# A change to a kernel

A Trainium2 kernel in raw Bass. Each change is traced through the code before it is run; then its result is given, and at the end why.

## The inputs

From the reference program:

~~~python
kernel_name = 'mk_xattn_ffn_d1_seqx_r8_0d5e2b'
~~~

The reference program's inputs, by name, type and shape:

~~~text
x: float32 [4, 256, 256]
ctx_512: float32 [4, 256, 64]
L0_xattn_W_k: float32 [64, 64]
L0_xattn_b_k: float32 [64]
L0_xattn_ln_gamma: float32 [256]
L0_xattn_ln_beta: float32 [256]
L0_ffn_router_w: float32 [32, 256]
L0_ffn_router_b: float32 [32]
L0_ffn_gate_w: float32 [32, 192, 256]
L0_ffn_up_w: float32 [32, 192, 256]
L0_ffn_down_w: float32 [32, 256, 192]
L0_ffn_shared_gate_w: float32 [192, 256]
L0_ffn_shared_up_w: float32 [192, 256]
L0_ffn_shared_down_w: float32 [256, 192]
~~~

## The kernel

This version passes the check below. Parts that the changes do not touch are left out, as marked.

~~~python
from contextlib import ExitStack
import concourse.bass as bass
from concourse import mybir
F32 = mybir.dt.float32
BF16 = mybir.dt.bfloat16
I32 = mybir.dt.int32
U32 = mybir.dt.uint32
ALU = mybir.AluOpType
ACT = mybir.ActivationFunctionType
AX = mybir.AxisListType
P = 128
B, S, H = 4, 256, 256
D = 64
NE, TOPK, I = 32, 4, 192
ROUTED_SCALE = 1.8
T = B * S
NT = T // P
TB = S // P
HALF = NT // 2
RSQRT_BITS = 0x5F3759DF
HC = H // P
GU = 2 * I
ROUTES = T * TOPK
PAIRS = NE // 2
PARTS = 4
PART_ROWS = P // PARTS
SPILL_PAIRS = 15
# ... lines 28 to 30 left out
TILES = NE + 2 * SPILL_PAIRS
SLOTS = 4
RING = 8
LEAD = 4
GROUP = 4
SHARED = NE
LATE = 24
# ... lines 38 to 48 stand in the diff
            return es.enter_context(nc.sbuf_tensor(name, shape, dt))
        def pb(name):
            return es.enter_context(nc.psum_tensor(name, [P, 512], F32))
        def sem(name):
# ... lines 53 to 59 stand in the diff
        W = HC * GU
        def space(room, first, end):
            at = [first]
            def take(parts, words, dt=F32):
                a = room[0:parts, at[0]:at[0] + words]
                at[0] += words
                assert at[0] <= end
                return a if dt == F32 else a.bitcast(dt)
            return take
        NC = NT * TOPK
        scratch = space(wgu, LATE * W, LAST * W)
# ... lines 71 to 74 left out
        outT = scratch(D, T)
        gam = scratch(D, S)
# ... lines 77 to 98 stand in the diff
        pre = spilled(P, 2 * (16 + NE)).rearrange("p (b e) -> p b e", b=2)
        base = spilled(P, NE)
        start_of = spilled(P, NC)
        place_i = spilled(P, 3 * NC, I32).rearrange("p (v n) -> p v n", v=3)
        place_f = spilled(P, 2 * NC).rearrange("p (v n) -> p v n", v=2)
        slot_e = spilled(P, 1)
        passed = spilled(P, NE)
        oh3 = oh.rearrange("p (n e) -> p n e", n=NC)
        oh4 = oh.rearrange("p (k c e) -> p k c e", k=NT, c=TOPK)
        prod4 = prod.rearrange("p (k c e) -> p k c e", k=NT, c=TOPK)
# ... lines 109 to 125 stand in the diff
        iota_f = sb("iota_f", [P, P])
# ... lines 127 to 133 stand in the diff
        rs_s = sb("rs_s", [P, NT])
        eps_x = sb("eps_x", [P, NT])
        eps_row = sb("eps_row", [P, 1])
        less_mean = sb("less_mean", [P, NT])
        sq_sum = sb("sq_sum", [P, 2, NT])
# ... lines 139 to 141 left out
        logits = sb("logits", [P, NT, NE])
# ... lines 143 to 149 left out
        idxf = sb("idxf", [P, NT, TOPK])
        idx = sb("idx", [P, TILES], I32)
# ... lines 152 to 157 stand in the diff
        sg = gate.rearrange("p (n i) -> p n i", n=2)
        h = sb("h", [P, 2 * I])
# ... lines 160 to 163 left out
        ps_x = [pb(f"ps_x{n}") for n in range(2)]
        ps_g = [pb(f"ps_g{n}") for n in range(2)]
        ps_h = [pb(f"ps_h{n}") for n in range(2)]
# ... lines 167 to 173 stand in the diff
        w_slot = [sem(f"w_slot{n}") for n in range(SLOTS)]
        dve_const, pool_const = sem("dve_const"), sem("pool_const")
        ctx_centred, kv_done, kv_copied, kvT_scaled = sem("ctx_centred"), sem("kv_done"), sem("kv_copied"), sem("kvT_scaled")
        oT_done, oT_copied = sem("oT_done"), sem("oT_copied")
        sim_done, sq_done, sim_read, z_ready, exp_done = sem("sim_done"), sem("sq_done"), sem("sim_read"), sem("z_ready"), sem("exp_done")
# ... lines 179 to 185 stand in the diff
        values_ready, eqr_ready, idx_done, idx_read = (
            sem(n) for n in ("values_ready", "eqr_ready", "idx_done", "idx_read"))
        spill_values, spill_eqr, spill_idx_done, spill_idx_read, spill_idx_ready = (
            sem(n) for n in ("spill_values", "spill_eqr", "spill_idx_done", "spill_idx_read",
                             "spill_idx_ready"))
        idx_ready, to_ready, spill_ready = sem("idx_ready"), sem("to_ready"), sem("spill_ready")
        dve_step, pool_step = sem("dve_step"), sem("pool_step")
        s_gu, s_silu, s_mul, s_hT, s_hTc, s_dn, s_sum = (
            sem(n) for n in ("s_gu", "s_silu", "s_mul", "s_hT", "s_hTc", "s_dn", "s_sum"))
        r_xT, r_xTc, r_gu, r_silu, r_mul, r_hT, r_hTc, r_dn, r_y = (
            sem(n) for n in ("r_xT", "r_xTc", "r_gu", "r_silu", "r_mul", "r_hT", "r_hTc", "r_dn", "r_y"))
# ... lines 197 to 200 left out
        def w_up(e, c):
            return wgu[:, (e * HC + c) * GU:(e * HC + c + 1) * GU]
        def w_up_all(e):
            return wgu[:, e * HC * GU:(e + 1) * HC * GU]
        def w_down0(e):
            return wda[:, e * H:(e + 1) * H]
        def w_down1(e):
            at = e % 2 * I1
            return wdb[at:at + I1, e // 2, :]
        def spill_slot(s):
            return (s + 1) % SLOTS
# ... lines 212 to 218 stand in the diff
        h_rest = [h[:, 2 * I0:2 * I0 + I1], h[:, 2 * I0 + I1:2 * I]]
# ... lines 220 to 226 stand in the diff
            return sim_bank(HALF + b)[:, S:S + TB * D]
# ... lines 228 to 231 left out
        def _(sp):
            xv = x.rearrange("(k p) h -> p k h", p=P)
            sp.dma_start(ctxT_s[0:D, :], ctxT).then_inc(ctx_in, 16)
            sp.dma_start(wkT_s[0:D, :], wkT).then_inc(ctx_in, 16)
            sp.dma_start(wkT_s[D:D + 1, :], bk).then_inc(ctx_in, 16)
            for n in range(2):
                sp.dma_start(xnT[:, :, n * 512:(n + 1) * 512], xT[:, :, n * 512:(n + 1) * 512]).then_inc(xT_in[n], 16)
                if n == 0:
                    sp.dma_start(gam, gamma.to_broadcast([D, S])).then_inc(affine_in, 16)
# ... lines 241 to 248 stand in the diff
                sp.dma_start(wgu[:, a * HC * GU:b * HC * GU], w_gu[:, a * HC * GU:b * HC * GU]).then_inc(done, 16)
# ... lines 250 to 256 stand in the diff
                load_group(g)
            rv = rows_d[1:T + 1, :].rearrange("(p k) h -> p k h", p=P)
            sp.dma_start(rows_d[0:1, :], x[0:1, :]).then_inc(rows_in, 16)
            for n in range(2):
                sp.wait_ge(x2_ready, 4 * n + 4)
# ... lines 262 to 275 stand in the diff
                    sp.wait_ge(r_dn, min(PARTS * (s + 2), 2 * SLOTS * 2))
                    if s == SLOTS - 1:
                        sp.wait_ge(spill_idx_done, 1)
                else:
                    sp.wait_ge(r_dn, NE + s - SLOTS + 1)
# ... lines 281 to 314 left out
        def _(pool):
# ... lines 316 to 320 left out
            g.affine_select(out=ident[:, :], in_=ident[:, :], compare_op=ALU.not_equal, fill=1.0,
                            base=0, pattern=[[-1, P]], channel_multiplier=1)
            g.affine_select(out=lower[:, :], in_=lower[:, :], compare_op=ALU.is_gt, fill=0.0,
                            base=0, pattern=[[1, P]], channel_multiplier=-1)
# ... lines 325 to 334 stand in the diff
                    pool.wait_ge(affine_in, 32)
                g.tensor_tensor(kvT[:, b, 1, :], kvT[:, b, 0, :], gam, ALU.mult).then_inc(kvT_scaled, 1)
            def gather(j):
                if j >= RING:
                    pool.wait_ge(r_xT, j - RING + 1)
                g.indirect_dma_start(xg[j % RING], None, rows_d, bass.IndirectOffsetOnAxis(ap=idx[:, j:j + 1], axis=0)).then_inc(
# ... lines 341 to 374 left out
        def _(act):
# ... lines 376 to 381 left out
            def copy_outT(b):
                act.wait_ge(oT_done, b + 1)
                a.activation(outT[:, b * S:(b + 1) * S], oT_bank(b), ACT.Copy).then_inc(oT_copied, 1)
            def square(k):
                act.wait_ge(sim_done, k + 1)
                a.activation(z2[:, k, :], sim_bank(k)[:, 0:S], ACT.Square, accum_out=sq_sum[:, 0, k:k + 1]).then_inc(sq_done, 1)
            def guess_sim(n):
# ... lines 389 to 392 left out
                a.activation(rs_s[:, cols], logs[:, 0, cols], ACT.Exp, scale=-0.5).then_inc(sim_guess, 1)
            def exponential(k):
                act.wait_ge(z_ready, k + 1)
                a.activation(z2[:, k, :], z2[:, k, :], ACT.Exp, bias=nmax[:, k:k + 1],
# ... lines 397 to 404 stand in the diff
                a.activation(logs[:, 1, cols], sq_sum[:, 1, cols], ACT.Ln, scale=1.0 / H, bias=eps_row[:, :]).then_inc(row_log, 1)
                act.wait_ge(row_log, n + 1)
                a.activation(rs[:, cols], logs[:, 1, cols], ACT.Exp, scale=-0.5).then_inc(row_guess, 1)
            def copy_xT(k):
# ... lines 409 to 485 stand in the diff
            def silu(m):
# ... lines 487 to 489 left out
                a.activation(gate[:, :], ps_g[m % 2][:, 0:2 * I], ACT.Silu).then_inc(m_silu, 1)
# ... lines 491 to 531 left out
        def _(pe):
# ... lines 533 to 540 left out
            def attend(b):
                if b % 2 == 0:
                    pe.wait_ge(xT_in[b // 2], 16)
                pe.wait_ge(kv_copied, 2 * b + 2)
                for c in range(TB):
                    k = TB * b + c
                    last = t.matmul(oT_bank(b), kv[:, k * D:(k + 1) * D], xnT[:, c, b * S:(b + 1) * S],
                                    start=(c == 0), stop=(c == TB - 1))
                last.then_inc(oT_done, 1)
            def similarity(b):
                pe.wait_ge(oT_copied, b + 1)
                pe.wait_ge(kvT_scaled, b + 1)
                for k in range(TB * b, TB * b + TB):
# ... lines 554 to 574 stand in the diff
            pe.wait_ge(pool_const, 1)
            warm(16)
            pe.wait_ge(ctx_in, 48)
            project(0)
            warm(2)
# ... lines 580 to 614 stand in the diff
                own = picked[:, n * HALF:(n + 1) * HALF, :]
# ... lines 616 to 622 left out
                if n == 1:
                    for k in range(NT):
                        last = t.matmul(ps_x[1][:, HALF * NE:(HALF + 1) * NE], ones[:, :], picked[:, k, :], start=(k == 0), stop=(k == NT - 1))
                last.then_inc(rank_done, 1)
            def make_lists():
# ... lines 628 to 686 stand in the diff
                    pe.wait_ge(r_xTc, j - 1)
                if j == 2 * LISTS_AFTER + 3:
                    pe.wait_ge(spill_idx_read, 1)
                for c in range(HC):
                    last = t.transpose(ps_x[j % 2][:, c * P:(c + 1) * P], xg[j % RING][:, c * P:(c + 1) * P], ident[:, :])
                last.then_inc(r_xT, 1)
            def up(m):
                n = m % 2
# ... lines 695 to 700 stand in the diff
                            t.matmul(bank[:, i * P:(i + 1) * P], w_up(2 * m + i, c)[:, at:at + I0], xgT[:, i, c, :],
# ... lines 702 to 721 left out
            def down(m):
                made = act_T[m % 2]
                pe.wait_ge(m_act, m + 1)
                for n in range(2):
                    j = 2 * m + n
# ... lines 727 to 733 stand in the diff
            def spill_down(q):
# ... lines 735 to 790 left out
        def _(dve):
# ... lines 792 to 796 left out
                return steps[0]
# ... lines 798 to 804 stand in the diff
                done[name] = step_of(ins)
            def after(name):
                dve.wait_ge(dve_step, done[name])
# ... lines 808 to 825 left out
                keep(("less_mean", n), v.tensor_scalar(less_mean[:, columns(n)], mv[:, columns(n), 0:1].rearrange("p k o -> p (k o)"),
                                                       -1.0, -1.0 / S, ALU.mult, ALU.add))
# ... lines 828 to 837 left out
            def sim_rsqrt(n):
                dve.wait_ge(sim_guess, n + 1)
                newton(0, n, rs_s[:, columns(n)])
            def scores(k):
                keep(("z", k), v.scalar_tensor_tensor(z2[:, k, :], sim_bank(k)[:, S:2 * S], rs_s[:, k:k + 1], bet, ALU.mult, ALU.add))
                dve.sem_inc(sim_read, 1)
            def highest(k):
                after(("z", k))
                v.tensor_reduce(nmax[:, k:k + 1], z2[:, k, :], AX.X, ALU.max, negate=True).then_inc(z_ready, 1)
            def inverse_sums(n):
# ... lines 848 to 861 stand in the diff
            def top_experts(k):
                after(("top", k))
                keep(("topi", k), v.max_index(topi[:, k, :], top[:, k, :], logits[:, k, :]))
            def one_hot(n):
                after(("topi", (n + 1) * HALF - 1))
                link(v.tensor_copy(idxf[:, columns(n), :], topi[:, columns(n), 0:TOPK]))
                half = slice(n * NC // 2, (n + 1) * NC // 2)
                v.tensor_tensor(oh3[:, half, :], iota_f[:, 0:NE].unsqueeze(1).to_broadcast([P, NC // 2, NE]),
                                idxf[:, columns(n), :].rearrange("p k c -> p (k c)").unsqueeze(2).to_broadcast([P, NC // 2, NE]),
# ... lines 871 to 880 stand in the diff
            centre_ctx(0)
            sum_ctx(2)
            centre_ctx(1)
            sum_ctx(3)
# ... lines 885 to 891 stand in the diff
            scores(0)
# ... lines 893 to 904 left out
            scores(6)
# ... lines 906 to 913 stand in the diff
            add_attention(3)
# ... lines 915 to 930 stand in the diff
                dve.wait_ge(oh_ready, n + 1)
# ... lines 932 to 940 stand in the diff
                keep(("prod", n), v.tensor_tensor(prod4[:, columns(n), :, :], oh4[:, columns(n), :, :],
# ... lines 942 to 944 left out
            def places(n):
                after(("prod", n))
                if n == 1:
                    after("total")
# ... lines 949 to 1014 stand in the diff
                link(v.tensor_scalar(over_i[:, :], over_i[:, :], 5, None, ALU.arith_shift_right))
# ... lines 1016 to 1039 left out
                link(v.tensor_copy(place_f[:, :, :], place_i[:, 1:3, :]))
            def spill_tiles():
# ... lines 1042 to 1061 stand in the diff
                dve.wait_ge(m_silu, m + 1)
                dve.wait_ge(m_up, m + 1)
                if m >= 2:
                    dve.wait_ge(r_dn, 2 * m - 2)
                v.tensor_tensor(act_T[m % 2], ps_h[m % 2][:, 0:2 * I], gate[:, :], ALU.mult).then_inc(m_act, 1)
# ... lines 1067 to 1098 left out
            spill_tiles()
# ... lines 1100 to 1106 stand in the diff
            spill_rows(8, 24)
# ... lines 1108 to 1146 left out
def kernel(x, ctx_512, L0_xattn_W_k, L0_xattn_b_k, L0_xattn_ln_gamma, L0_xattn_ln_beta, L0_ffn_router_w,
# ... lines 1148 to 1153 left out
        return np.concatenate([np.asarray(routed), np.asarray(shared)[None]], axis=0)
    gate_up = np.concatenate([all_experts(L0_ffn_gate_w, L0_ffn_shared_gate_w),
                              all_experts(L0_ffn_up_w, L0_ffn_shared_up_w)], axis=1)
    down = all_experts(L0_ffn_down_w, L0_ffn_shared_down_w)
    arrays = {
# ... lines 1159 to 1161 left out
        "wkT": np.asarray(L0_xattn_W_k).T,
# ... lines 1163 to 1171 stand in the diff
    arrays = {f"in_{n}": np.ascontiguousarray(a) for n, a in arrays.items()}
# ... lines 1173 to 1178 left out
~~~

## The check

Each version is built for the chip and then run in the instruction-level simulator with its race detector on. The run must end, and the outputs must be finite and agree with the reference within bounds. A version can fail by a data race, a semaphore race, a deadlock, NaN or inf, wrong values, a read of memory that it has not written, or a refusal by the build. The simulator fills memory that was never written with NaN and refuses most reads of bytes that still belong to an earlier tile. The race detector takes semaphore waits and drains, with what follows from them, as order. Queue order serves between TensorE's matmuls and transposes, except in the row-tile case below; on another engine it does not order a compute instruction's write after an earlier compute instruction's read, whatever the distance. It also counts as data races, when nothing orders them, two engines on one PSUM bank and 32-partition quadrant, reads included; two matmuls from different row tiles of one tiling mode into one bank and quadrant; and two Pool instructions in which different Q7 cores both read or both write the same 16 partitions, the cores being counted from each operand's start partition. A wait on an engine's compute instruction covers its earlier compute instructions. Most reads of SBUF or PSUM bytes last written under another tensor's name are refused, padding included.

## Change 1, to the kernel above

~~~diff
--- before.py
+++ after.py
@@ -38,11 +38,15 @@
 FIRST = TOPK
 CHUNKS = ((0, 1), (1, 2), (2, 4), (4, 6), (6, 7), (7, 8))
 BEFORE_ROWS = 4
+NEXT = 28
+FUSED = GU + NE
+SLOT_BITS, TOKEN_BITS = 18, 20
+FIRST_ROUTE = 64 * NT * TOPK
 I0, I1 = 128, 64
 BOTH = 2 * I0
 LN_EPS, SIM_EPS = 1e-5, 1e-6
 SIM_SCALE = float(H) ** -0.5
-def build(nc, x, xT, ctxT, wkT, bk, gamma, beta, routerT, router_b, w_gu, w_da, w_db, out):
+def build(nc, x, xT, ctxT, wkT, bk, gamma, beta, w_sh, router_b, w_gu, w_da, w_db, out):
     es = ExitStack()
     with es:
         def sb(name, shape, dt=F32):
@@ -53,7 +57,8 @@
             return es.enter_context(nc.semaphore(name))
         rows_d = nc.dram_tensor("rows_d", [T + 1, H], F32, kind="Internal").ap()
         y_d = nc.dram_tensor("y_d", [ROUTES + TILES * P, H], F32, kind="Internal").ap()
-        wgu = sb("wgu", [P, (NE + 1) * HC * GU])
+        wgu = sb("wgu", [P, NE * HC * GU])
+        wsh = sb("wsh", [P, HC, FUSED])
         wda = sb("wda", [P, (NE + 1) * H])
         wdb = sb("wdb", [P, PAIRS + 1, H])
         LAST = NE - 1
@@ -77,22 +82,23 @@
         bet = scratch(P, S)
         stats = scratch(P, NT * 6).rearrange("p (k s) -> p k s", k=NT)
         ctx_sum = scratch(D + 1, B)
-        scratch = space(wgu, LATE * W, LAST * W)
+        scratch = space(wgu, LATE * W, NEXT * W)
         twos = scratch(P, NC * NE // 4, BF16).rearrange("p (k c e) -> p k c e", k=NT, c=2)
         picked = scratch(P, NT * NE // 2, BF16).rearrange("p (k e) -> p k e", k=NT)
         prod = scratch(P, NC * NE)
-        lists = scratch(P, NC * NE, BF16)
-        eqr = scratch(P, NC * P // 2, BF16)
+        lists = scratch(P, NC * NE // 2, BF16)
+        eqr_first = scratch(P, NC * P // 4, BF16).rearrange("p (n r) -> p n r", n=NC // 2)
         held = space(wgu, LAST * W, NE * W)
         oh = held(P, NC * NE // 2, BF16)
         total = held(P, NE)
         place = held(P, NC)
         found = held(P, NE, I32)
         empty = held(P, NE)
+        token = held(P, NE, I32)
         spilled = space(wgu, 0, 4 * W)
         spill_prod = spilled(P, NC * NE)
         eqj = spilled(P, NC * NE // 2, BF16)
-        spill_list = spilled(P, NC * NE, BF16)
+        spill_list = spilled(P, NC * NE // 2, BF16)
         spilled = space(wda, 0, 2 * H)
         over_i = spilled(P, NE, I32)
         over_f = spilled(P, NE)
@@ -109,17 +115,15 @@
         prod3 = prod.rearrange("p (n e) -> p n e", n=NC)
         spill_prod3 = spill_prod.rearrange("p (n e) -> p n e", n=NC)
         eqj3 = eqj.rearrange("p (n j) -> p n j", n=NC)
-        lists4 = lists.rearrange("p (n v j) -> p n v j", n=NC, v=2)
-        spill_list4 = spill_list.rearrange("p (n v j) -> p n v j", n=NC, v=2)
-        eqr3 = eqr.rearrange("p (n r) -> p n r", n=NC)
+        lists3 = lists.rearrange("p (n j) -> p n j", n=NC)
+        spill_list3 = spill_list.rearrange("p (n j) -> p n j", n=NC)
         xres = sb("xres", [P, NT, H])
         xn = sb("xn", [P, NT, H])
         xnT = sb("xnT", [P, HC, T])
         z2 = xn
         spill_eqr3 = xnT.rearrange("p c t -> p (c t)").bitcast(BF16).rearrange("p (n r) -> p n r", n=NC)
-        rt_w = sb("rt_w", [P, HC, NE])
-        rt_b = sb("rt_b", [1, NE])
-        ones_row = sb("ones_row", [1, P])
+        eqr3 = [eqr_first[:, n, :] if n < NC // 2 else spill_eqr3[:, n, :] for n in range(NC)]
+        rt_b = sb("rt_b", [P, NE])
         ident = sb("ident", [P, P])
         lower = sb("lower", [P, P], BF16)
         ones = sb("ones", [P, P], BF16)
@@ -127,7 +131,7 @@
         iota_b = sb("iota_b", [P, P], BF16)
         pcol = sb("pcol", [P, 1])
         dummy = sb("dummy_row", [P, TILES])
-        route_no = sb("route_no", [P, NC], BF16)
+        weight_i = sb("weight_i", [P, 1], I32)
         wide = sb("wide", [P, 512], BF16)
         mv = sb("mv", [P, NT, 2])
         rs = sb("rs", [P, NT])
@@ -152,6 +156,7 @@
         to = sb("to", [P, TILES], I32)
         slot_ei = sb("slot_ei", [P, 1], I32)
         spills = sb("spills", [P, 1], I32)
+        token_weight = weight_i[:, :].bitcast(F32)
         xg = [xn[:, u, :] for u in range(RING)]
         xgT = sb("xgT", [P, 2, HC, P])
         gate = sb("gate", [P, 2 * I])
@@ -167,7 +172,7 @@
         ps_y = [pb(f"ps_y{n}") for n in range(2)]
         x_in = [sem(f"x_in{n}") for n in range(2)]
         xT_in = [sem(f"xT_in{n}") for n in range(2)]
-        ctx_in, affine_in, router_in = sem("ctx_in"), sem("affine_in"), sem("router_in")
+        ctx_in, affine_in, router_in, w_fused = sem("ctx_in"), sem("affine_in"), sem("router_in"), sem("w_fused")
         w_shared = sem("w_shared")
         w_group = [sem(f"w_group{n}") for n in range(LATE // GROUP)]
         w_pair = [sem(f"w_pair{n}") for n in range((NE - LATE) // 2)]
@@ -179,7 +184,7 @@
         sim_arg, sim_log, sim_guess, row_log, row_guess = (
             sem(n) for n in ("sim_arg", "sim_log", "sim_guess", "row_log", "row_guess"))
         xT_done, xT_copied = sem("xT_done"), sem("xT_copied")
-        x2_added, dev_done, x2_ready = sem("x2_added"), sem("dev_done"), sem("x2_ready")
+        x2_added, dev_done, rs_ready, x2_ready = sem("x2_added"), sem("dev_done"), sem("rs_ready"), sem("x2_ready")
         logit_done, logit_copied = sem("logit_done"), sem("logit_copied")
         top_ready, wexp_done, rows_in = sem("top_ready"), sem("wexp_done"), sem("rows_in")
         oh_ready, picked_ready, rank_done, rank_read = sem("oh_ready"), sem("picked_ready"), sem("rank_done"), sem("rank_read")
@@ -212,7 +217,10 @@
         def spill_down1(s, n):
             at = s % 2 * I1
             return wdb[at:at + I1, s // 2 % 2 * PARTS + n, :]
-        shared_h = [h[:, n * I:(n + 1) * I] for n in range(2)]
+        y_flat = y.rearrange("p a h -> p (a h)")
+        xgT_flat = xgT.rearrange("p a c t -> p (a c t)")
+        shared_h = ([y_flat[:, n * I:(n + 1) * I] for n in range(5)] + [xgT_flat[:, n * I:(n + 1) * I] for n in range(2)]
+                    + [h[:, 0:I]])
         shared_hT0 = [hT[:, 2 * n * P:(2 * n + 1) * P] for n in range(2)]
         shared_hT1 = [hT[0:I1, (2 * n + 1) * P:(2 * n + 2) * P] for n in range(2)]
         h_first = [h[:, 0:I0], h[:, I0:2 * I0]]
@@ -220,7 +228,9 @@
         hT_first = [hT[:, 0:P], hT[:, P:2 * P]]
         hT_rest = [hT[0:I1, 2 * P:3 * P], hT[I1:2 * I1, 2 * P:3 * P]]
         def sim_bank(k):
-            return (ps_g, ps_y, ps_x, ps_h)[k // 2][k % 2]
+            return (ps_x, ps_g, ps_h, ps_y)[k // 2][k % 2]
+        fused_bank = [ps_g[0], ps_g[1], ps_h[0], ps_h[1], ps_y[0], ps_y[1], ps_g[0], ps_g[1]]
+        shared_bank = [ps_y[0], ps_y[1], ps_g[0], ps_g[1], ps_y[0], ps_y[1], ps_g[1], ps_h[1]]
         def kvT_bank(b):
             return sim_bank(HALF + b)[0:D, 0:S]
         def kv_bank(b):
@@ -241,8 +251,8 @@
                     sp.dma_start(xres[:, 0:4, :], xv[:, 0:4, :]).then_inc(x_in[0], 16)
                     sp.dma_start(bet, beta.to_broadcast([P, S])).then_inc(affine_in, 16)
             sp.dma_start(xres[:, 4:8, :], xv[:, 4:8, :]).then_inc(x_in[1], 16)
-            sp.dma_start(rt_w[:, :, :], routerT).then_inc(router_in, 16)
-            sp.dma_start(rt_b[:, :], router_b).then_inc(router_in, 16)
+            sp.dma_start(wsh[:, :, :], w_sh).then_inc(w_fused, 16)
+            sp.dma_start(rt_b[:, :], router_b.to_broadcast([P, NE])).then_inc(router_in, 16)
             by_pair = w_db[:, 0:NE * H].rearrange("i (m t h) -> i m t h", t=2, h=H)
             def load_group(g):
                 a, b, done = g * GROUP, (g + 1) * GROUP, w_group[g]
@@ -250,7 +260,6 @@
                 sp.dma_start(wda[:, a * H:b * H], w_da[:, a * H:b * H]).then_inc(done, 16)
                 for t in range(2):
                     sp.dma_start(wdb[t * I1:(t + 1) * I1, a // 2:b // 2, :], by_pair[:, a // 2:b // 2, t, :]).then_inc(done, 16)
-            sp.dma_start(w_up_all(SHARED), w_gu[:, SHARED * HC * GU:(SHARED + 1) * HC * GU]).then_inc(w_shared, 16)
             sp.dma_start(w_down0(SHARED), w_da[:, SHARED * H:(SHARED + 1) * H]).then_inc(w_shared, 16)
             sp.dma_start(w_down1(SHARED), w_db[:, SHARED * H:(SHARED + 1) * H]).then_inc(w_shared, 16)
             for g in range(BEFORE_ROWS):
@@ -262,14 +271,16 @@
                 sp.dma_start(rv[:, 4 * n:4 * n + 4, :], xn[:, 4 * n:4 * n + 4, :]).then_inc(rows_in, 16)
             for g in range(BEFORE_ROWS, LATE // GROUP):
                 load_group(g)
-            sp.wait_ge(idx_done, 1)
             def load_late(e):
                 done = w_pair[(e - LATE) // 2]
                 sp.dma_start(w_up_all(e), w_gu[:, e * HC * GU:(e + 1) * HC * GU]).then_inc(done, 16)
                 sp.dma_start(w_down0(e), w_da[:, e * H:(e + 1) * H]).then_inc(done, 16)
                 sp.dma_start(w_down1(e), w_db[:, e * H:(e + 1) * H]).then_inc(done, 16)
-            for e in range(LATE, LAST):
-                sp.wait_ge(r_dn, e - LATE + 1)
+            sp.wait_ge(sim_read, NT)
+            for e in range(NEXT, LAST):
+                load_late(e)
+            sp.wait_ge(idx_done, 1)
+            for e in range(LATE, NEXT):
                 load_late(e)
             def load_spill(s):
                 if s < SLOTS:
@@ -325,10 +336,9 @@
             g.iota(iota_f[:, :], pattern=[[1, P]], base=0, channel_multiplier=0, allow_small_or_imprecise_dtypes=True)
             g.iota(iota_b[:, :], pattern=[[1, P]], base=0, channel_multiplier=0, allow_small_or_imprecise_dtypes=True)
             g.iota(pcol[:, :], pattern=[[0, 1]], base=0, channel_multiplier=1, allow_small_or_imprecise_dtypes=True)
-            g.iota(dummy[:, :], pattern=[[P, TILES]], base=ROUTES + FIRST, channel_multiplier=1, allow_small_or_imprecise_dtypes=True)
-            g.memset(wide[:, :], 0.0)
-            g.iota(route_no[:, :], pattern=[[1, NC]], base=FIRST, channel_multiplier=0,
-                   allow_small_or_imprecise_dtypes=True).then_inc(pool_const, 1)
+            g.iota(dummy[:, :], pattern=[[P, TILES]], base=ROUTES + FIRST_ROUTE, channel_multiplier=1, allow_small_or_imprecise_dtypes=True)
+            g.iota(weight_i[:, :], pattern=[[0, 1]], base=64 << 23, channel_multiplier=1 << 23)
+            g.memset(wide[:, :], 0.0).then_inc(pool_const, 1)
             for b in range(B):
                 pool.wait_ge(kv_copied, 2 * b + 1)
                 if b == 0:
@@ -397,8 +407,7 @@
                              accum_out=esum[:, k:k + 1]).then_inc(exp_done, 1)
             def deviation(k):
                 act.wait_ge(x2_added, k + 1)
-                a.activation(xn[:, k, :], xres[:, k, :], ACT.Square, bias=less_mean[:, k:k + 1],
-                             accum_out=sq_sum[:, 1, k:k + 1]).then_inc(dev_done, 1)
+                a.activation(xn[:, k, :], xres[:, k, :], ACT.Square, accum_out=sq_sum[:, 1, k:k + 1]).then_inc(dev_done, 1)
             def guess_row(n):
                 cols = slice(n * HALF, (n + 1) * HALF)
                 act.wait_ge(dev_done, (n + 1) * HALF)
@@ -409,77 +418,84 @@
                 act.wait_ge(xT_done, k + 1)
                 a.activation(xnT[:, :, k * P:(k + 1) * P], ps_x[k % 2][:, 0:HC * P].rearrange("p (c t) -> p c t", c=HC),
                              ACT.Copy).then_inc(xT_copied, 1)
-            def copy_logits(k):
-                act.wait_ge(logit_done, k + 1)
-                a.activation(logits[:, k, :], ps_h[k % 2][:, 0:NE], ACT.Copy).then_inc(logit_copied, 1)
+            def normalise(k):
+                if k % HALF == 0:
+                    act.wait_ge(rs_ready, k // HALF + 1)
+                a.activation(xn[:, k, :], xres[:, k, :], ACT.Copy, scale=rs[:, k:k + 1]).then_inc(x2_ready, 1)
             def shared_silu(s):
-                act.wait_ge(s_gu, s + 1)
+                act.wait_ge(logit_copied, s + 1)
                 if s >= 2:
                     act.wait_ge(s_mul, s - 1)
-                a.activation(sg[:, s % 2, :], ps_g[s % 2][:, 0:I], ACT.Silu).then_inc(s_silu, 1)
+                a.activation(sg[:, s % 2, :], fused_bank[s][:, 0:I], ACT.Silu, scale=rs[:, s:s + 1]).then_inc(s_silu, 1)
             def shared_copy(s):
                 act.wait_ge(s_hT, s + 1)
+                if s >= 2:
+                    act.wait_ge(s_dn, s - 1)
                 a.activation(shared_hT0[s % 2], ps_h[s % 2][:, 0:P], ACT.Copy)
                 a.activation(shared_hT1[s % 2], ps_h[s % 2][0:I1, P:2 * P], ACT.Copy).then_inc(s_hTc, 1)
             copy_kv(0)
             copy_kv(1)
             copy_outT(0)
             copy_kv(2)
+            copy_outT(1)
             square(0)
             square(1)
-            copy_outT(1)
             copy_kv(3)
+            copy_outT(2)
             square(2)
             square(3)
-            copy_outT(2)
+            copy_outT(3)
             guess_sim(0)
             square(4)
             square(5)
-            copy_outT(3)
+            square(6)
+            square(7)
             exponential(0)
-            square(6)
             exponential(1)
-            square(7)
             guess_sim(1)
             exponential(2)
             exponential(3)
             exponential(4)
             exponential(5)
             deviation(0)
+            copy_xT(0)
+            deviation(1)
             exponential(6)
-            deviation(1)
+            copy_xT(1)
             deviation(2)
             exponential(7)
+            copy_xT(2)
             deviation(3)
             guess_row(0)
+            copy_xT(3)
             deviation(4)
             deviation(5)
-            copy_xT(0)
+            copy_xT(4)
             deviation(6)
-            copy_xT(1)
             deviation(7)
             guess_row(1)
+            copy_xT(5)
             a.preload_act_table_set("silu_and_others")
-            copy_xT(2)
-            copy_logits(0)
-            copy_xT(3)
-            copy_logits(1)
             shared_silu(0)
-            copy_logits(2)
-            copy_logits(3)
+            copy_xT(6)
             shared_silu(1)
-            copy_xT(4)
-            copy_xT(5)
-            copy_logits(4)
-            copy_xT(6)
-            copy_logits(5)
             copy_xT(7)
-            copy_logits(6)
-            copy_logits(7)
+            normalise(0)
+            shared_silu(2)
+            normalise(1)
+            shared_silu(3)
+            normalise(2)
+            normalise(3)
+            shared_silu(4)
+            normalise(4)
+            shared_silu(5)
+            normalise(5)
+            normalise(6)
+            shared_silu(6)
+            normalise(7)
+            shared_silu(7)
             for s in range(NT):
                 shared_copy(s)
-                if s + 2 < NT:
-                    shared_silu(s + 2)
             def copy_rows_T(j):
                 act.wait_ge(r_xT, j + 1)
                 a.activation(xgT[:, j % 2, :, :], ps_x[j % 2][:, 0:HC * P].rearrange("p (c t) -> p c t", c=HC), ACT.Copy).then_inc(r_xTc, 1)
@@ -554,21 +570,23 @@
                     t.matmul(sim_bank(k)[:, :], outT[:, k * P:(k + 1) * P], kvT[:, b, :, :].rearrange("p g s -> p (g s)"),
                              start=True, stop=True).then_inc(sim_done, 1)
             def transpose_x(k):
-                pe.wait_ge(x2_ready, k + 1)
+                pe.wait_ge(x2_added, k + 1)
                 if k >= 2:
                     pe.wait_ge(xT_copied, k - 1)
                 for c in range(HC):
-                    last = t.transpose(ps_x[k % 2][:, c * P:(c + 1) * P], xn[:, k, c * P:(c + 1) * P], ident[:, :])
+                    last = t.transpose(ps_x[k % 2][:, c * P:(c + 1) * P], xres[:, k, c * P:(c + 1) * P], ident[:, :])
                 last.then_inc(xT_done, 1)
-            def route(k):
+            def fused_up(k):
                 pe.wait_ge(xT_copied, k + 1)
                 if k == 0:
-                    pe.wait_ge(router_in, 32)
-                if k >= 2:
-                    pe.wait_ge(logit_copied, k - 1)
+                    pe.wait_ge(w_fused, 16)
+                pe.wait_ge(sim_read, min(k + 3, NT))
+                if k >= 6:
+                    pe.wait_ge(s_mul, k - 5)
                 for c in range(HC):
-                    t.matmul(ps_h[k % 2][:, 0:NE], xnT[:, c, k * P:(k + 1) * P], rt_w[:, c, :], start=(c == 0), stop=False)
-                t.matmul(ps_h[k % 2][:, 0:NE], ones_row[:, :], rt_b[:, :], start=False, stop=True).then_inc(logit_done, 1)
+                    last = t.matmul(fused_bank[k][:, 0:FUSED], xnT[:, c, k * P:(k + 1) * P], wsh[:, c, :],
+                                    start=(c == 0), stop=(c == HC - 1))
+                last.then_inc(s_gu, 1)
             def warm(count):
                 for _ in range(count):
                     t.matmul(sim_bank(0)[:, :], ones[:, :], wide[:, :], start=True, stop=True)
@@ -580,35 +598,31 @@
             project(1)
             warm(2)
             attend(0)
-            warm(2)
             project(2)
-            warm(2)
+            attend(1)
             similarity(0)
-            attend(1)
             project(3)
+            attend(2)
             similarity(1)
-            attend(2)
+            attend(3)
             similarity(2)
-            attend(3)
             similarity(3)
-            def shared_up(s):
+            def shared_transpose(s):
+                pe.wait_ge(s_mul, max(s + 1, 4))
                 if s >= 2:
-                    pe.wait_ge(s_mul, s - 1)
-                for c in range(HC):
-                    last = t.matmul(ps_g[s % 2][:, 0:GU], xnT[:, c, s * P:(s + 1) * P], w_up(SHARED, c),
-                                    start=(c == 0), stop=(c == HC - 1))
-                last.then_inc(s_gu, 1)
-            def shared_transpose(s):
-                pe.wait_ge(s_mul, s + 1)
-                pe.wait_ge(logit_copied, NT)
-                t.transpose(ps_h[s % 2][:, 0:P], shared_h[s % 2][:, 0:I0], ident[:, :])
-                t.transpose(ps_h[s % 2][0:I1, P:2 * P], shared_h[s % 2][:, I0:I], ident[:, :]).then_inc(s_hT, 1)
+                    pe.wait_ge(s_hTc, s - 1)
+                t.transpose(ps_h[s % 2][:, 0:P], shared_h[s][:, 0:I0], ident[:, :])
+                t.transpose(ps_h[s % 2][0:I1, P:2 * P], shared_h[s][:, I0:I], ident[:, :]).then_inc(s_hT, 1)
             def shared_down(s):
                 pe.wait_ge(s_hTc, s + 1)
-                if s >= 2:
-                    pe.wait_ge(s_sum, s - 1)
-                t.matmul(ps_y[s % 2][:, 0:H], shared_hT0[s % 2], w_down0(SHARED), start=True, stop=False)
-                t.matmul(ps_y[s % 2][:, 0:H], shared_hT1[s % 2], w_down1(SHARED), start=False, stop=True).then_inc(s_dn, 1)
+                if s == 0:
+                    pe.wait_ge(w_shared, 32)
+                if s < 4:
+                    pe.wait_ge(s_mul, s + 5)
+                elif s < 7:
+                    pe.wait_ge(s_sum, (1, 2, 4)[s - 4])
+                t.matmul(shared_bank[s][:, 0:H], shared_hT0[s % 2], w_down0(SHARED), start=True, stop=False)
+                t.matmul(shared_bank[s][:, 0:H], shared_hT1[s % 2], w_down1(SHARED), start=False, stop=True).then_inc(s_dn, 1)
             def rank(n):
                 pe.wait_ge(picked_ready, n + 1)
                 pe.wait_ge(xT_copied, NT - 1 + n)
@@ -628,59 +642,54 @@
                 pe.wait_ge(rank_read, 1)
                 for n in range(NC):
                     if n % (NC // 2) == 0:
-                        pe.wait_ge(values_ready, 4 * n // NC + 2)
+                        pe.wait_ge(values_ready, 2 * n // NC + 1)
                     pe.wait_ge(eqr_ready, n + 1)
-                    last = t.matmul(ps_x[0][:, 0:2 * NE], eqr3[:, n, :], lists4[:, n, :, :], start=(n == 0), stop=(n == NC - 1))
+                    last = t.matmul(ps_x[0][:, 0:NE], eqr3[n], lists3[:, n, :], start=(n == 0), stop=(n == NC - 1))
                 last.then_inc(idx_done, 1)
             def make_spill_lists():
-                pe.wait_ge(spill_values, 2)
+                pe.wait_ge(spill_values, 1)
                 pe.wait_ge(spill_eqr, 1)
                 pe.wait_ge(r_xTc, 2 * LISTS_AFTER + 2)
                 for n in range(NC):
-                    last = t.matmul(ps_x[1][:, HC * P:HC * P + 2 * NE], spill_eqr3[:, n, :], spill_list4[:, n, :, :], start=(n == 0), stop=(n == NC - 1))
+                    last = t.matmul(ps_x[1][:, HC * P:HC * P + NE], spill_eqr3[:, n, :], spill_list3[:, n, :], start=(n == 0), stop=(n == NC - 1))
                 last.then_inc(spill_idx_done, 1)
             def keep_warm(count):
                 for _ in range(count):
-                    t.matmul(ps_y[1][:, :], ones[:, :], wide[:, :], start=True, stop=True)
-            pe.wait_ge(sim_read, NT)
-            keep_warm(10)
+                    t.matmul(ps_x[0][:, :], ones[:, :], wide[:, :], start=True, stop=True)
+            pe.wait_ge(sim_read, 1)
+            keep_warm(18)
             transpose_x(0)
             transpose_x(1)
-            route(0)
-            keep_warm(2)
+            fused_up(0)
             transpose_x(2)
-            route(1)
-            pe.wait_ge(w_shared, 48)
-            shared_up(0)
+            fused_up(1)
             transpose_x(3)
-            route(2)
-            keep_warm(2)
-            route(3)
-            shared_up(1)
+            fused_up(2)
             transpose_x(4)
+            fused_up(3)
             transpose_x(5)
-            route(4)
+            fused_up(4)
             transpose_x(6)
-            route(5)
             transpose_x(7)
+            fused_up(5)
             rank(0)
-            route(6)
-            route(7)
+            fused_up(6)
+            fused_up(7)
             shared_transpose(0)
-            shared_up(2)
             shared_transpose(1)
-            shared_up(3)
+            shared_down(0)
             rank(1)
-            for s in range(NT):
-                shared_down(s)
-                if s == 2:
-                    make_lists()
-                    continue
-                later = s + 2 if s < 2 else s + 1
-                if later < NT:
-                    shared_transpose(later)
-                    if later + 2 < NT:
-                        shared_up(later + 2)
+            for s in range(2, 6):
+                shared_transpose(s)
+                if s < 5:
+                    shared_down(s - 1)
+            make_lists()
+            shared_down(4)
+            shared_transpose(6)
+            shared_down(5)
+            shared_transpose(7)
+            shared_down(6)
+            shared_down(7)
             def rows_T(j):
                 pe.wait_ge(gathered[j % RING], 16 * (j // RING + 1))
                 if j >= 2:
@@ -695,6 +704,8 @@
                 pe.wait_ge(r_xTc, 2 * m + 2)
                 if m >= 2:
                     pe.wait_ge(m_act, m - 1)
+                else:
+                    pe.wait_ge(s_sum, (3, NT)[m])
                 for bank, at, done in ((ps_g[n], 0, m_gate), (ps_h[n], I, m_up)):
                     for i in range(2):
                         for c in range(HC):
@@ -727,7 +738,7 @@
                     if m >= 1:
                         pe.wait_ge(r_y, j - 1)
                     else:
-                        pe.wait_ge(s_sum, NT - 1 + n)
+                        pe.wait_ge(s_sum, 5 + n)
                     t.matmul(ps_y[n][:, 0:H], made[:, n * P:(n + 1) * P], w_down0(j), start=True, stop=False)
                 for n in range(2):
                     t.matmul(ps_y[n][:, 0:H], made[n * I1:(n + 1) * I1, BOTH:BOTH + P], w_down1(2 * m + n), start=False, stop=True).then_inc(r_dn, 1)
@@ -798,7 +809,6 @@
             def link(ins):
                 dve.wait_ge(dve_step, step_of(ins))
             link(v.memset(ctxT_s[D:D + 1, :], 1.0))
-            v.memset(ones_row[:, :], 1.0)
             v.memset(eps_row[:, :], LN_EPS)
             done = {}
             def keep(name, ins):
@@ -848,14 +858,25 @@
                 dve.wait_ge(exp_done, (n + 1) * HALF)
                 link(v.reciprocal(rsum[:, columns(n)], esum[:, columns(n)]))
             def add_attention(k):
+                after(("centred", k))
                 v.scalar_tensor_tensor(xres[:, k, :], z2[:, k, :], rsum[:, k:k + 1], xres[:, k, :], ALU.mult, ALU.add).then_inc(x2_added, 1)
             def row_rsqrt(n):
                 dve.wait_ge(dev_done, (n + 1) * HALF)
                 link(v.tensor_scalar(arg[:, 1, columns(n)], sq_sum[:, 1, columns(n)], 1.0 / H, LN_EPS, ALU.mult, ALU.add))
                 dve.wait_ge(row_guess, n + 1)
                 newton(1, n, rs[:, columns(n)])
-            def normalise(k):
-                v.tensor_scalar(xn[:, k, :], xres[:, k, :], less_mean[:, k:k + 1], rs[:, k:k + 1], ALU.add, ALU.mult).then_inc(x2_ready, 1)
+                dve.sem_inc(rs_ready, 1)
+            def centre(k):
+                after(("less_mean", k // HALF))
+                keep(("centred", k), v.tensor_scalar(xres[:, k, :], xres[:, k, :], less_mean[:, k:k + 1], None, ALU.add))
+            def evict_logits(k):
+                dve.wait_ge(s_gu, k + 1)
+                if k == 0:
+                    dve.wait_ge(router_in, 16)
+                if k % HALF == 0:
+                    dve.wait_ge(rs_ready, k // HALF + 1)
+                v.scalar_tensor_tensor(logits[:, k, :], fused_bank[k][:, GU:FUSED], rs[:, k:k + 1], rt_b[:, :],
+                                       ALU.mult, ALU.add).then_inc(logit_copied, 1)
             def top_values(k):
                 dve.wait_ge(logit_copied, k + 1)
                 keep(("top", k), v.max(top[:, k, :], logits[:, k, :]))
@@ -871,10 +892,13 @@
                                 ALU.is_equal).then_inc(oh_ready, 1)
             def shared_product(s):
                 dve.wait_ge(s_silu, s + 1)
-                v.tensor_tensor(shared_h[s % 2], ps_g[s % 2][:, I:GU], sg[:, s % 2, :], ALU.mult).then_inc(s_mul, 1)
+                v.scalar_tensor_tensor(shared_h[s], fused_bank[s][:, I:GU], rs[:, s:s + 1], sg[:, s % 2, :],
+                                       ALU.mult, ALU.mult).then_inc(s_mul, 1)
             def shared_sum(s):
                 dve.wait_ge(s_dn, s + 1)
-                v.tensor_tensor(xres[:, s, :], ps_y[s % 2][:, 0:H], xres[:, s, :], ALU.add).then_inc(s_sum, 1)
+                dve.wait_ge(x2_ready, s + 1)
+                v.scalar_tensor_tensor(xres[:, s, :], shared_bank[s][:, 0:H], less_mean[:, s:s + 1], xres[:, s, :],
+                                       ALU.subtract, ALU.add).then_inc(s_sum, 1)
             dve.wait_ge(ctx_in, 48)
             sum_ctx(0)
             sum_ctx(1)
@@ -885,7 +909,11 @@
             centre_ctx(2)
             centre_ctx(3)
             moments(0)
+            for k in range(HALF):
+                centre(k)
             moments(1)
+            for k in range(HALF, NT):
+                centre(k)
             dve.wait_ge(affine_in, 32)
             sim_argument(0)
             sim_rsqrt(0)
@@ -906,8 +934,8 @@
             highest(5)
             inverse_sums(0)
             add_attention(0)
+            add_attention(1)
             highest(6)
-            add_attention(1)
             scores(7)
             add_attention(2)
             highest(7)
@@ -915,16 +943,9 @@
             inverse_sums(1)
             add_attention(4)
             add_attention(5)
+            add_attention(6)
+            add_attention(7)
             row_rsqrt(0)
-            normalise(0)
-            normalise(1)
-            add_attention(6)
-            normalise(2)
-            add_attention(7)
-            normalise(3)
-            row_rsqrt(1)
-            for k in range(HALF, NT):
-                normalise(k)
             def half(n):
                 return slice(n * NC // 2, (n + 1) * NC // 2)
             def pick(n):
@@ -932,9 +953,7 @@
                 link(v.tensor_tensor(twos[:, columns(n), :, :], oh4[:, columns(n), 0:2, :], oh4[:, columns(n), 2:4, :], ALU.add))
                 v.tensor_tensor(picked[:, columns(n), :], twos[:, columns(n), 0, :], twos[:, columns(n), 1, :], ALU.add).then_inc(picked_ready, 1)
             def values(n):
-                v.tensor_scalar(lists4[:, half(n), 0, :], oh3[:, half(n), :], pcol[:, :], None, ALU.mult).then_inc(values_ready, 1)
-                v.tensor_tensor(lists4[:, half(n), 1, :], oh3[:, half(n), :],
-                                route_no[:, half(n)].unsqueeze(2).to_broadcast([P, NC // 2, NE]), ALU.mult).then_inc(values_ready, 1)
+                v.tensor_scalar(lists3[:, half(n), :], oh3[:, half(n), :], token_weight, None, ALU.mult).then_inc(values_ready, 1)
             def place_products(n):
                 dve.wait_ge(rank_done, n + 1)
                 ranks = ps_x[n][:, 0:HALF * NE].rearrange("p (k e) -> p k e", k=HALF)
@@ -949,66 +968,75 @@
                 link(v.tensor_reduce(place[:, half(n)], prod3[:, half(n), :], AX.X, ALU.add))
                 dve.sem_inc(rank_read, 1)
             def row_hot(first, end):
+                if end > NC // 2:
+                    dve.wait_ge(s_gu, NT)
                 for n in range(first, end):
-                    v.tensor_scalar(eqr3[:, n, :], iota_b[:, :], place[:, n:n + 1], None, ALU.is_equal).then_inc(eqr_ready, 1)
+                    v.tensor_scalar(eqr3[n], iota_b[:, :], place[:, n:n + 1], 1.0 + n / NC, ALU.is_equal, ALU.mult).then_inc(eqr_ready, 1)
             dve.wait_ge(pool_const, 1)
+            evict_logits(0)
+            evict_logits(1)
             top_values(0)
             top_values(1)
             top_experts(0)
+            evict_logits(2)
+            top_experts(1)
             top_values(2)
-            top_experts(1)
+            evict_logits(3)
+            top_experts(2)
             top_values(3)
-            top_experts(2)
             top_experts(3)
             one_hot(0)
             pick(0)
+            values(0)
+            row_rsqrt(1)
+            evict_logits(4)
+            top_values(4)
             shared_product(0)
-            values(0)
-            top_values(4)
-            top_values(5)
             top_experts(4)
             shared_product(1)
-            top_values(6)
+            evict_logits(5)
+            top_values(5)
             top_experts(5)
             place_products(0)
+            shared_product(2)
+            places(0)
+            evict_logits(6)
+            top_values(6)
+            shared_product(3)
+            top_experts(6)
+            row_hot(0, 6)
+            evict_logits(7)
             top_values(7)
-            top_experts(6)
-            places(0)
+            shared_product(4)
             top_experts(7)
             one_hot(1)
             pick(1)
-            row_hot(0, 8)
-            shared_product(2)
+            row_hot(6, 14)
             place_products(1)
             places(1)
-            row_hot(8, 16)
-            shared_product(3)
+            row_hot(14, 16)
+            shared_product(5)
             values(1)
-            shared_sum(0)
-            row_hot(16, 24)
-            shared_product(4)
-            shared_sum(1)
+            row_hot(16, 20)
+            shared_product(6)
+            row_hot(20, 24)
+            shared_product(7)
             row_hot(24, 32)
-            shared_product(5)
-            shared_sum(2)
             def gather_rows(a, many, bank):
-                link(v.tensor_copy(empty[:, 0:many], bank[:, NE:NE + many]))
-                link(v.scalar_tensor_tensor(found[:, 0:many], bank[:, 0:many], float(NT * TOPK), empty[:, 0:many], ALU.mult, ALU.add))
-                return v.tensor_scalar(idx[:, a:a + many], found[:, 0:many], 2, None, ALU.arith_shift_right)
-            def scatter_rows(a, many):
+                bits = bank[:, 0:many].bitcast(I32)
+                link(v.tensor_scalar(token[:, 0:many], bits, TOKEN_BITS, None, ALU.arith_shift_right))
+                return v.tensor_scalar(idx[:, a:a + many], token[:, 0:many], float(1 - FIRST_ROUTE // TOPK), 0.0, ALU.add, ALU.max)
+            def scatter_rows(a, many, bank):
+                bits = bank[:, 0:many].bitcast(I32)
+                link(v.tensor_scalar(found[:, 0:many], bits, SLOT_BITS, None, ALU.arith_shift_right))
+                dve.sem_inc(idx_read if a == 0 else spill_idx_read, 1)
                 link(v.scalar_tensor_tensor(empty[:, 0:many], found[:, 0:many], 0.0, dummy[:, a:a + many], ALU.is_equal, ALU.mult))
-                return v.scalar_tensor_tensor(to[:, a:a + many], found[:, 0:many], -float(FIRST), empty[:, 0:many], ALU.add, ALU.add)
+                return v.scalar_tensor_tensor(to[:, a:a + many], found[:, 0:many], -float(FIRST_ROUTE), empty[:, 0:many], ALU.add, ALU.add)
             dve.wait_ge(idx_done, 1)
             gather_rows(0, NE, ps_x[0]).then_inc(idx_ready, 1)
-            dve.sem_inc(idx_read, 1)
-            scatter_rows(0, NE).then_inc(to_ready, 1)
-            shared_product(6)
-            shared_sum(3)
-            shared_sum(4)
-            shared_product(7)
-            shared_sum(5)
-            shared_sum(6)
-            shared_sum(7)
+            scatter_rows(0, NE, ps_x[0]).then_inc(to_ready, 1)
+            for s in range(NT):
+                shared_sum(s)
             def spill_starts():
                 link(v.memset(pre[:, :, :], 0.0))
                 link(v.tensor_scalar(over_i[:, :], total[:, :], float(PART_ROWS - 1 - P), None, ALU.add))
@@ -1042,20 +1070,17 @@
                 link(v.tensor_tensor(eqj3, iota_b[:, 0:NE].unsqueeze(1).to_broadcast([P, NC, NE]),
                                      place_f[:, 1, :].unsqueeze(2).to_broadcast([P, NC, NE]), ALU.is_equal))
             def spill_tokens():
-                v.tensor_scalar(spill_list4[:, :, 0, :], eqj3, pcol[:, :], None, ALU.mult).then_inc(spill_values, 1)
-            def spill_routes():
-                v.tensor_tensor(spill_list4[:, :, 1, :], eqj3, route_no[:, :].unsqueeze(2).to_broadcast([P, NC, NE]),
-                                ALU.mult).then_inc(spill_values, 1)
+                v.tensor_scalar(spill_list3, eqj3, token_weight, None, ALU.mult).then_inc(spill_values, 1)
             def spill_rows(first, end):
                 for n in range(first, end):
-                    last = v.tensor_scalar(spill_eqr3[:, n, :], iota_b[:, :], place_f[:, 0, n:n + 1], None, ALU.is_equal)
+                    last = v.tensor_scalar(spill_eqr3[:, n, :], iota_b[:, :], place_f[:, 0, n:n + 1], 1.0 + n / NC, ALU.is_equal, ALU.mult)
                 if end == NC:
                     last.then_inc(spill_eqr, 1)
             def spill_lists():
                 dve.wait_ge(spill_idx_done, 1)
-                link(gather_rows(NE, TILES - NE, ps_x[1][:, HC * P:HC * P + 2 * NE]))
-                dve.sem_inc(spill_idx_read, 1)
-                link(scatter_rows(NE, TILES - NE))
+                found_at = ps_x[1][:, HC * P:HC * P + NE]
+                link(gather_rows(NE, TILES - NE, found_at))
+                link(scatter_rows(NE, TILES - NE, found_at))
                 dve.sem_inc(spill_idx_ready, 1)
             incl = pre[:, 1, 16:]
             def product(m):
@@ -1100,7 +1125,6 @@
             spill_tokens()
             product(5)
             evictions(4)
-            spill_routes()
             spill_rows(0, 8)
             product(6)
             evictions(5)
@@ -1163,9 +1187,9 @@
         "bk": np.asarray(L0_xattn_b_k).reshape(1, D),
         "gamma": np.asarray(L0_xattn_ln_gamma).reshape(1, S),
         "beta": np.asarray(L0_xattn_ln_beta).reshape(1, S),
-        "routerT": np.asarray(L0_ffn_router_w).T.reshape(HC, P, NE).transpose(1, 0, 2),
+        "w_sh": np.concatenate([gate_up[NE], np.asarray(L0_ffn_router_w)], axis=0).reshape(FUSED, HC, P).transpose(2, 1, 0),
         "router_b": np.asarray(L0_ffn_router_b).reshape(1, NE),
-        "w_gu": gate_up.reshape(NE + 1, GU, HC, P).transpose(3, 0, 2, 1).reshape(P, -1),
+        "w_gu": gate_up[:NE].reshape(NE, GU, HC, P).transpose(3, 0, 2, 1).reshape(P, -1),
         "w_da": down[:, :, :I0].transpose(2, 0, 1).reshape(I0, -1),
         "w_db": down[:, :, I0:].transpose(2, 0, 1).reshape(I1, -1),
     }
~~~

### Trace

1. The diff in order.
- Constants: `NEXT`, `FUSED` = 384+32 = 416, bit-shift constants, `FIRST_ROUTE` = 64·8·4 = 2048.
- SBUF: `wgu` loses the shared expert, `wsh` is new, `lists` and `eqr` shrink, and `token` and `weight_i` are added. `rt_w` and `ones_row` go.
- Semaphores `w_fused` and `rs_ready` are new. `shared_h` becomes eight views over `y`, `xgT` and `h`.
- `sim_bank` is remapped, and `fused_bank` and `shared_bank` are new.
- SP: the loads of experts 28 to 30 move earlier. Pool: new iota.
- ACT: `normalise` moves here, `copy_logits` goes, and the silu/copy order changes.
- PE: `fused_up` replaces `route` and `shared_up`, and the order of `shared_transpose`, `shared_down` and `rank` changes.
- DVE: `centre`, `evict_logits` and scaled products are added, and indices are decoded by shifts. Host arrays follow.

2. Does the scratch fit? W = 2·384 = 768 words. The second space is 4·768 = 3072 words, and it holds 256+128+1024+512+1024 = 2944. `held` has 768 words and takes 512+5·32 = 672. Both asserts hold.

3. Is the new encoding right? `weight_i` on partition p is (64+p)<<23, at most 191<<23 = 1602224128, below 2^31. Read as fp32 it is a power of two, which bf16 holds exactly. The other operand is `1.0 + n / NC` with NC = 32, five mantissa bits, also exact in bf16. The product has bits (64+p)<<23 | n<<18. Shifted by 18 it gives 2048+32p+n, and shifted by 20 it gives 512+8p+n//4. `idx` adds 1−512, giving the token plus one. An empty slot gives 0, clamped by `max 0.0`, and its `to` is `dummy` − 2048 = ROUTES+row. The values agree.

4. Do the fused banks collide with earlier data? `fused_up(6)` returns to `ps_g[0]` and waits `s_mul >= 1`, the product that read it. `fused_up(7)` waits for 2. `fused_up(2)` uses `ps_h[0]` = `sim_bank(4)`, and its `xT_copied` wait follows `x2_added`, which follows `highest(5)`. These reuses close.

5. Do the shared-down banks close? `shared_down(0)` waits `s_mul >= 5` (`ps_y[0]` was `fused_bank[4]`), and `shared_down(3)` waits for 8. Downs 4, 5 and 6 wait `s_sum` 1, 2 and 4, matching banks y0, y1 and g1. Down 7 in `ps_h[1]` follows `s_hTc >= 8`, after ACT's last read of it. No bank is overwritten early.

6. Is `dve.sem_inc(sim_read, 1)` enough for the earlier uses? `scores` calls `keep`, which records a step and does not wait, so the increment is not attached to the reading instruction. The Trainium skill's PSUM page says an increment on a trailing sequencer instruction is no completion signal. `keep_warm(18)` now writes `ps_x[0]` = `sim_bank(0)` after `sim_read >= 1`. SP loads late experts after `sim_read >= NT`, in the wgu range where the first scratch lay. Whether this builder's `sem_inc` is sequencer-only is not printed, so this stays a possible race.

7. Can the three queues all advance in the new order? ACT first. Its list ends `shared_silu(6)`, `normalise(7)`, `shared_silu(7)`, and only then `for s in range(NT): shared_copy(s)`.
- `shared_silu(0)` needs `logit_copied >= 1` and no `s_mul`.
- `shared_silu(4)` needs `logit_copied >= 5` and `s_mul >= 3`.
- `shared_silu(7)` needs `logit_copied >= 8` and, from `act.wait_ge(s_mul, s - 1)`, `s_mul >= 6`.
The sixth increment of `s_mul` comes from `shared_product(5)`, since the products are issued in order 0 to 7.

8. Where is `shared_product(5)` on DVE? After `shared_product(4)` come `top_experts(7)`, `one_hot(1)`, `pick(1)`, `row_hot(6, 14)`, `place_products(1)`, `places(1)`, `row_hot(14, 16)`, then `shared_product(5)`. `place_products(1)` begins `dve.wait_ge(rank_done, n + 1)`, so it waits for 2. Each `rank` call increments `rank_done` once through `last.then_inc(rank_done, 1)`. The value 2 therefore needs `rank(1)` on PE. `oh_ready` and `picked_ready` reach 2 before this point and do not help.

9. Where is `rank(1)` on PE? The order is `fused_up(7)`, `shared_transpose(0)`, `shared_transpose(1)`, `shared_down(0)`, `rank(1)`.
- `shared_transpose(0)` and `(1)` need `s_mul >= 4`. That is met after `shared_product(3)`, whose silu needs only `logit_copied >= 4` and `s_mul >= 2`.
- `shared_down(0)` begins `pe.wait_ge(s_hTc, s + 1)`, a wait for `s_hTc >= 1`.
`s_hTc` is incremented only in `shared_copy`, and `shared_copy(0)` sits on ACT behind `shared_silu(7)`.

10. Does any other increment break this ring? ACT `shared_silu(7)` needs `shared_product(5)`. DVE `shared_product(5)` lies behind `place_products(1)`, which needs `rank(1)`. PE `rank(1)` lies behind `shared_down(0)`, which needs `shared_copy(0)`, which lies behind `shared_silu(7)`. At the stop `s_mul` = 5, `rank_done` = 1 and `s_hTc` = 0. The semaphores have no other writers in the printed code. In the old order `rank(1)` preceded every `shared_down`, and the copies alternated with the silus, so this ring is new. Each queue takes its waits in order; the LDWEIGHTS pull-ahead that the Trainium skill's TensorE page describes cannot carry a whole `rank(1)` past an unmet wait.

11. Are earlier points reachable? `rank(0)` needs `picked_ready >= 1` and `xT_copied >= 7`. `copy_xT(6)` on ACT follows `shared_silu(0)`, which needs only `logit_copied >= 1`. `fused_up(6)` and `fused_up(7)` need `s_mul` 1 and 2, both issued ahead of `place_products(0)`. The machines reach the ring of step 10.

12. Weighing: encoding, space and bank reuse come out sound. The early `sim_read` uses are a possible data race resting on an unprinted property. The ring over ACT, DVE and PE is closed on every schedule by printed lines. The forecast is that the run halts with ACT on `s_mul`, DVE on `rank_done` and PE on `s_hTc`.

Verdict before the run: it deadlocks (chance of passing: 3 in 100).

### Result

The version failed with a data race.

~~~text
PsumBankConflict: PSUM bank conflict (core 0): PE WRITE(ps_x0) and the earlier DVE READ(ps_x0) both use PSUM bank 0, partitions 0-31, and nothing orders them: the earlier instruction is DVE instruction #43 and engine PE is only synchronized with DVE instructions through #42.
Prior Instruction I-5705 : DVE TensorScalarPtr wait:S[dve_step]>=36 out=[dt.float32@xn_set:[[2048, 128], [1, 256]]] in=[dt.float32@ps_x0_set+256:[[512, 128], [1, 256]], dt.float32@rs_s_set:[[8, 128], [1, 1]], dt.float32@wgu_set+23360:[[24576, 128], [1, 256]]] op0=AluOpType.mult reverse0=False op1=AluOpType.add reverse1=False apply_transpose=False is_tensor_scalar_addr=False is_scalar_tensor_tensor=True is_tensor_tensor_scan=False negate_second_output=False  update:S[dve_step]++1
Current Instruction I-3920 :  PE Matmult wait:S[sim_read]>=1 out=[dt.float32@ps_x0_set:[[512, 128], [1, 512]]] in=[dt.bfloat16@wide_set:[[512, 128], [1, 512]], dt.bfloat16@ones_set:[[128, 128], [1, 128]]] start_tensor_calc=True stop_tensor_calc=True tile_size=(128, 128) tile_position=(0, 0) 
~~~

## Trying a fix

Step 6: PE's `keep_warm(18)` passes `sim_read >= 1` while DVE #43, `scores(0)` reading `ps_x0`, is covered only through #42. Increment after the `z` wait in `highest`, serving every reader. Steps 7 to 10 give a second fault: `rank(1)` must precede `shared_down(0)`.

~~~diff
--- before.py
+++ after.py
@@ -678,6 +678,6 @@
             shared_transpose(0)
             shared_transpose(1)
+            rank(1)
             shared_down(0)
-            rank(1)
             for s in range(2, 6):
                 shared_transpose(s)
@@ -851,7 +851,7 @@
             def scores(k):
                 keep(("z", k), v.scalar_tensor_tensor(z2[:, k, :], sim_bank(k)[:, S:2 * S], rs_s[:, k:k + 1], bet, ALU.mult, ALU.add))
-                dve.sem_inc(sim_read, 1)
             def highest(k):
                 after(("z", k))
+                dve.sem_inc(sim_read, 1)
                 v.tensor_reduce(nmax[:, k:k + 1], z2[:, k, :], AX.X, ALU.max, negate=True).then_inc(z_ready, 1)
             def inverse_sums(n):
~~~

`highest(k)` waits for the step of `scores(k)`, so `sim_read` then counts finished reads, still eight, for PE and SP alike. With `rank(1)` first, `place_products(1)`, `shared_product(5)`, `shared_silu(7)` and `shared_copy(0)` follow in turn, and `shared_down(0)` needs nothing later. The order of the `highest` calls is partly left out but likely rising, as `z_ready` demands. The remaining risk is a further race behind the first, in left-out lines. Chance of passing: 80 in 100.

The patched version passed the check.

The run confirms that the two edits together pass; no chip ran the patched version. The `sim_read` edit cures the reported race and adds no wait, only a later increment. The `rank(1)` move was not tested alone, so the ring rests on the recount from printed waits. It gives up `shared_down(0)` ahead of `rank(1)`, part of the change's order. The order of the `highest` calls was partly a guess at left-out lines.

## Why change 1 failed

The Trainium skill's PSUM page gives the rule: semaphore operations are sequencer instructions, and an increment on a trailing one is no completion signal.

Before the change PE waited for `sim_read` at `NT` and warmed `ps_y[1]`, then `sim_bank(3)`. The `after` waits in later `highest` calls had already completed the read of that bank.

SP was not exposed: `bet` starts at word 23360 of `wgu`, inside expert 30's words 23040 to 23807, which `load_late(30)` overwrites, but SP first waits for `x2_ready` at 8, which through `rs_ready` follows the `z` wait in `highest(7)`, so the read in `scores(7)` is complete by then.

A chip could be harmed: the page says a TensorE write meeting a VectorE read in one bank and quadrant raises `PSUM_COLLISION` and may return wrong data.

The trace in hindsight. Step 6 found the exact pair but left it open: "Whether this builder's `sem_inc` is sequencer-only is not printed, so this stays a possible race". The PSUM page it cites classes semaphore operations as sequencer-only. The printed code shows the same care: `places` and `scatter_rows` put `link(...)`, a completion wait, ahead of `dve.sem_inc`, while `scores` has only `keep`.

Step 12 then ranked this below the ring, although the checker reports missing order whatever the timing, and `keep_warm(18)` comes long before `shared_down(0)`.

The ring of steps 7 to 10 recounts correctly, but the first run stopped at the race before reaching it. It stays a likely second fault, since no run had the race cured and the ring left in. The patched version does not have it: `rank(1)` now precedes `shared_down(0)`, so its wait for `s_hTc` no longer holds back `rank_done`.

To carry over. When a change lowers a wait's threshold or moves the write behind it to another bank, check that the increment is attached to the last reader or to a later engine instruction whose completion covers it, or follows a completion wait or a drain, or that something else orders the write after the read; a bare `sem_inc` right after the reader proves nothing about that reader.
